# A change to a kernel

A Trainium2 kernel in raw Bass. Each change is traced through the code before it is run; then its result is given, and at the end why.

## The inputs

From the reference program:

~~~python
kernel_name = 'mk_vit_tower_d4_tok_img1024_r4_225faa'
~~~

The reference program's inputs, by name, type and shape:

~~~text
x: float32 [32, 3, 96, 96]
L0_tok_weight: float32 [256, 768]
L0_tok_class_token: float32 [1, 1, 256]
L0_tok_pos_embedding: float32 [1, 1, 256]
L0_attn_Wq: float32 [256, 256]
L0_attn_Wk: float32 [256, 256]
L0_attn_Wv: float32 [256, 256]
L0_attn_u: float32 [16, 16]
L0_attn_v: float32 [16, 16]
L0_attn_Wo: float32 [256, 256]
L0_attn_bo: float32 [256]
L0_ffn_w1: float32 [1024, 256]
L0_ffn_conv_w: float32 [1024, 1, 3]
L0_ffn_conv_b: float32 [1024]
L0_ffn_w2: float32 [256, 1024]
L1_attn_W1: float32 [256, 256]
L1_attn_b1: float32 [256]
L1_attn_W2: float32 [16, 256]
L1_attn_b2: float32 [16]
L1_attn_W3: float32 [16, 256]
L1_attn_b3: float32 [16]
L1_attn_A: float32 [256, 16]
L1_ffn_W1: float32 [4, 256, 1024]
L1_ffn_b1: float32 [4, 1024]
L1_ffn_W2: float32 [4, 1024, 256]
L1_ffn_b2: float32 [4, 256]
L1_ffn_Wu: float32 [256, 1]
L1_ffn_bu: float32 [1]
L2_attn_W_in: float32 [256, 1024]
L2_attn_conv_w: float32 [4, 1, 512]
L2_attn_conv_b: float32 [512]
L2_attn_W_x: float32 [512, 96]
L2_attn_W_dt: float32 [64, 512]
L2_attn_b_dt: float32 [512]
L2_attn_A_log: float32 [512, 16]
L2_attn_D: float32 [512]
L2_attn_W_out: float32 [512, 256]
L2_ffn_router_w: float32 [256, 16]
L2_ffn_gate_w: float32 [16, 256, 256]
L2_ffn_up_w: float32 [16, 256, 256]
L2_ffn_down_w: float32 [16, 256, 256]
L3_attn_w_ln1: float32 [256]
L3_attn_w_ln2: float32 [256]
L3_attn_W_qkvz: float32 [256, 3072]
L3_attn_W_ba: float32 [256, 16]
L3_attn_conv_w: float32 [2048, 4]
L3_attn_dt_bias: float32 [8]
L3_attn_A_log: float32 [8]
L3_attn_gate_norm_w: float32 [128]
L3_attn_W_out: float32 [1024, 256]
L3_attn_W_router: float32 [256, 8]
L3_attn_W_gate_e: float32 [8, 256, 128]
L3_attn_W_up_e: float32 [8, 256, 128]
L3_attn_W_down_e: float32 [8, 128, 256]
L3_ffn_w_ln1: float32 [256]
L3_ffn_Wq: float32 [256, 1024]
L3_ffn_Wkva: float32 [256, 64]
L3_ffn_Wkvb: float32 [32, 512]
L3_ffn_Wo: float32 [1024, 256]
L3_ffn_w_ln2: float32 [256]
L3_ffn_Wgate: float32 [256, 8]
L3_ffn_expert_bias: float32 [8]
L3_ffn_Wg: float32 [8, 256, 128]
L3_ffn_Wu: float32 [8, 256, 128]
L3_ffn_Wd: float32 [8, 128, 256]
L3_ffn_sWg: float32 [1, 256, 128]
L3_ffn_sWu: float32 [1, 256, 128]
L3_ffn_sWd: float32 [1, 128, 256]
~~~

## The kernel

This version passes the check below. Parts that the changes do not touch are left out, as marked.

~~~python
import math
from contextlib import ExitStack
import concourse.bass as bass
import numpy as np
from concourse import mybir
ALU = mybir.AluOpType
ACT = mybir.ActivationFunctionType
F32 = mybir.dt.float32
F32R = mybir.dt.float32r
BF16 = mybir.dt.bfloat16
U32 = mybir.dt.uint32
X = mybir.AxisListType.X
P = 128
B, S, D = 32, 37, 256
G = 3
TT = G * S
NT = 11
T = NT * TT
KC = D // P
NCH = 3
CH = T // NCH
BANK = 512
ROWS = [(0, 96), (96, TT)]
ROUND = 12582912.0
def sems(nc, stack, names):
    made = {n: nc.alloc_semaphore(n) for n in names.split()}
    for sem in made.values():
        nc.gpsimd.nop().then_inc(sem, 1)
    nc.all_engine_barrier()
    stack.callback(lambda: nc.clear_and_free_semaphores(list(made.values())))
    return made
def bufs(nc, stack):
    def sb(name, shape, dt=F32):
        return stack.enter_context(nc.sbuf_tensor(name, shape, dt))
    def ps(name, shape, dt=F32):
        return stack.enter_context(nc.psum_tensor(name, shape, dt))
    return sb, ps
def chain(eng, sem, at=0):
    n = [0]
    def link(ins):
        n[0] += 1
        ins.then_inc(sem, 1)
        eng.wait_ge(sem, at + n[0] + 1)
    link.count = lambda: n[0]
    return link
def flat2(ap):
    return ap.rearrange("p a d -> p (a d)")
def span(i, n):
    return slice(i * n, (i + 1) * n) if isinstance(i, int) else bass.ds(i * n if n > 1 else i, n)
def norm_transpose(nc, name, h, xT, ident, eps, center, w_dram=None, w_plus=0.0, x_tok=None, turn=True,
                   loads=()):
    with ExitStack() as stack:
        sb, ps = bufs(nc, stack)
# ... lines 54 to 61 left out
        half = sb(f"{name}_half", [TT, NT])
# ... lines 63 to 69 left out
        block = stack.enter_context(nc.Block())
        @block.sync
        def _(sp):
            if w_dram is not None:
                sp.dma_start(w[:, :], w_dram).then_inc(s["w_loaded"], 16)
            for dst, src in loads:
                sp.dma_start(dst, src).then_inc(s["loaded"], 16)
            if loads:
                sp.wait_ge(s["loaded"], 16 * len(loads) + 1)
# ... lines 79 to 120 left out
        def _(pool):
            for n, (a, b) in enumerate(halves):
                pool.wait_ge(s["var_ready"], n + 2)
                nc.gpsimd.tensor_tensor(rstd[:, a:b], var[:, a:b], half[:, a:b], ALU.pow).then_inc(s["rstd_ready"], 1)
# ... lines 125 to 161 left out
        sb, ps = bufs(nc, stack)
# ... lines 163 to 169 left out
        ones = sb("tok_ones", [P, P])
# ... lines 171 to 175 left out
        add = sb("tok_addend", [TT, NT, D])
        pos = sb("tok_pos", [TT, D])
        ss = sb("tok_ssb", [TT, NT])
        ms = sb("tok_msb", [TT, NT])
        mx = sb("tok_mx", [TT, NT])
        half = sb("tok_halfb", [TT, NT])
# ... lines 182 to 190 left out
        block = stack.enter_context(nc.Block())
# ... lines 192 to 205 left out
            def squares(g):
                act.wait_ge(s[f"tok_x{g}"], 33)
                for t in range(*parts[g]):
                    if t >= 2:
                        act.wait_ge(s["tok_ss"], t)
                    nc.scalar.activation(junk[:, t % 2, :], x[:, t, :], ACT.Square, accum_out=ss[:, t:t + 1]
                                         ).then_inc(s["tok_ss"], 1)
# ... lines 213 to 329 left out
        sb, ps = bufs(nc, stack)
# ... lines 331 to 360 left out
        pT = sb("a_pTb", [TT, PG, TT])
# ... lines 362 to 367 left out
        block = stack.enter_context(nc.Block())
# ... lines 369 to 432 left out
            def project(i):
                pe.wait_ge(s["a_oT"], i + 2)
                for g in range(PG):
                    m = min(G, H - G * g) * 16
                    last = nc.tensor.matmul(psT[0:TT, 1, 0:D], oT[0:m, g, :], wo[0:m, g, :],
                                            start=(g == 0), stop=(g == PG - 1))
                last.then_inc(s["a_out_mm"], 1)
# ... lines 440 to 622 left out
    SP = S + 2
    with ExitStack() as stack:
        sb, ps = bufs(nc, stack)
# ... lines 626 to 628 left out
        cw = sb("f_cw", [P, FC, 3])
# ... lines 630 to 637 left out
        ones = sb("f_ones_b", [P, P])
# ... lines 639 to 650 left out
        acc = [sb(f"f_acc{u}", [P, B + 1, S]) for u in range(2)]
# ... lines 652 to 661 left out
        block = stack.enter_context(nc.Block())
# ... lines 663 to 676 left out
            def first_tap(c, u):
                act.wait_ge(s["f_hp"], 3 * c + 4)
                act.wait_ge(s["f_silu"], c)
                nc.scalar.activation(acc[u][:, :, :], hp[u][:, :, 0:S], ACT.Identity, scale=flat2(cw[:, span(c, 1), 0:1]),
                                     bias=cb[:, span(c, 1)]).then_inc(s["f_conv1"], 1)
            def silu(c, u):
                act.wait_ge(s["f_conv3"], c + 2)
                nc.scalar.activation(flat2(act1[:, span(c, 1), :]), acc[u][:, :, :].rearrange("p b j -> p (b j)"),
                                     ACT.Silu).then_inc(s["f_silu"], 1)
# ... lines 686 to 867 left out
        _, ps = bufs(nc, stack)
# ... lines 869 to 873 left out
        pp = ps(f"{name}_pp", [P, NBK, BANK])
        block = stack.enter_context(nc.Block())
# ... lines 876 to 887 left out
        def _(dve):
            for m, (a, b) in enumerate(parts):
                dve.wait_ge(s_mm, m + 2)
                nc.vector.tensor_tensor(dst[:, a:b, :],
                                        pp[0:TT, m % NBK, 0:(b - a) * n].rearrange("p (t n) -> p t n", n=n),
                                        bias[:, :].unsqueeze(1).broadcast_to([TT, b - a, n]), ALU.add
                                        ).then_inc(s_done, 1)
def stage_gate1(nc, d, h, xT, ident):
    N = 16
    W = D + 2 * N
    with ExitStack() as stack:
        sb, ps = bufs(nc, stack)
# ... lines 900 to 910 left out
        block = stack.enter_context(nc.Block())
        @block.scalar
        def _(act):
            nc.scalar.activation(e[:, :, :], pre[:, :, 0:D], ACT.Abs).then_inc(s["g_abs"], 1)
            act.wait_ge(s["g_abs"], 2)
            nc.scalar.activation(e[:, :, :], e[:, :, :], ACT.Exp, scale=-1.0).then_inc(s["g_exp"], 1)
            act.wait_ge(s["g_exp"], 2)
            nc.scalar.activation(ln[:, :, :], e[:, :, :], ACT.Ln, bias=1.0).then_inc(s["g_ln"], 1)
# ... lines 919 to 936 left out
        block = stack.enter_context(nc.Block())
        @block.scalar
        def _(act):
            for k in range(KC):
                nc.scalar.activation(xh[:, k, :], xT[:, k, :], ACT.Copy).then_inc(s[f"{name}_high"], 1)
        @block.vector
        def _(dve):
            for k in range(KC):
                dve.wait_ge(s[f"{name}_high"], k + 2)
                nc.vector.tensor_tensor(xl[:, k, :], xT[:, k, :], xh[:, k, :].bitcast(F32), ALU.subtract
                                        ).then_inc(s[f"{name}_low"], 1)
# ... lines 948 to 950 left out
def experts(nc, name, w_dram, w0, gates, xh, xl, h, E, U, FC, gated, up_bias=None):
# ... lines 952 to 956 left out
    WC = BW + (D if biases else 0)
    UP = 3 * FC
# ... lines 959 to 961 left out
    with ExitStack() as stack:
        sb, ps = bufs(nc, stack)
# ... lines 964 to 969 left out
        wh = [sb(f"{name}_whb{u}", [P, WC], F32R) for u in range(U)]
        wl = [sb(f"{name}_wlb{u}", [P, WC], F32R) for u in range(U)]
        HW = (LAG + 1) * 4 * TT if LAG == 1 else T
        hh = sb(f"{name}_hh", [P, FC, HW], F32R)
        hl = sb(f"{name}_hl", [P, FC, HW], F32R)
# ... lines 975 to 981 left out
        block = stack.enter_context(nc.Block())
# ... lines 983 to 1013 left out
        def _(pool):
            with pool.Fori(0, E // U) as i:
                for u in range(U):
                    r, q = raw(i, u)
                    pool.wait_ge(s[f"wh{r}"], q + 2)
                    nc.gpsimd.tensor_tensor(wl[u][:, :], w[r][:, :], wh[u][:, :].bitcast(F32), ALU.subtract
                                            ).then_inc(s[f"split{r}"], 1)
        @block.tensor
        def _(pe):
            def up(i, u, g):
                lo, hi = GROUPS[g]
                N = (hi - lo) * TT
# ... lines 1026 to 1083 left out
        def _(act):
# ... lines 1085 to 1089 left out
            def main(i, u, n):
                g, f = divmod(n, FC)
                lo, hi = GROUPS[g]
                N = (hi - lo) * TT
# ... lines 1094 to 1129 left out
        def _(dve):
# ... lines 1131 to 1148 left out
            def unit(i, u, g, before):
                lo, hi = GROUPS[g]
                N = (hi - lo) * TT
# ... lines 1152 to 1180 left out
def stage_ffn1(nc, d, h, xT, ident):
    E = 4
    with ExitStack() as stack:
        sb, ps = bufs(nc, stack)
# ... lines 1185 to 1200 left out
            def _(act):
                nc.scalar.activation(u[:, :, :], z[:, :, :], ACT.Sigmoid).then_inc(s["e_u"], 1)
# ... lines 1203 to 1218 left out
        xh, xl = (sb(f"e_x{n}", [P, KC, T + 1], F32R) for n in "hl")
# ... lines 1220 to 1236 left out
def stage_scan(nc, d, h, xT, ident):
    DI, R, N, K = 512, 64, 16, 4
    C = DI // P
    SP = S + K - 1
    NB = (B + 1) // NCH
    W = C * CH
    with ExitStack() as stack:
        sb, ps = bufs(nc, stack)
# ... lines 1245 to 1272 left out
            def _(sp):
                sp.wait_ge(s["s_dbl"], NCH + 1)
                for t in range(NCH):
                    for m in range(2):
                        sp.dma_start(bc_dram[t, :, m, :], xdbl[R + m * N:R + (m + 1) * N, t * CH:(t + 1) * CH]
                                     ).then_inc(s["s_bc_out"], 16)
                sp.wait_ge(s["s_bc_out"], 6 * 16 + 1)
# ... lines 1280 to 1307 left out
                def first_tap(c):
                    act.wait_ge(s["s_x"], 3 * c + 4)
                    if c >= 2:
                        act.wait_ge(s["s_xc_done"], c)
                    nc.scalar.activation(acc[c % 2][:, :, :], xp[c % 2][:, :, 0:S], ACT.Identity, scale=cw[:, c, 0:1],
                                         bias=cb[:, c:c + 1]).then_inc(s["s_tap0"], 1)
# ... lines 1314 to 1338 left out
            def _(pool):
                for n in range(2):
                    nc.gpsimd.memset(xp[n][:, :, :], 0.0).then_inc(s["s_edge"], 1)
                for t in range(NCH):
                    pool.wait_ge(s["s_u"], t + 2)
                    lf, ef = (flat2(x[:, t, :, :]) for x in (ln, e))
                    nc.gpsimd.tensor_tensor(lf, lf, ef, ALU.subtract).then_inc(s["s_log"], 1)
# ... lines 1346 to 1398 left out
        with ExitStack() as inner:
            sb2, ps2 = bufs(nc, inner)
            HC, YB, DB = 2, 6, 4
            HW = HC * CH
# ... lines 1403 to 1424 left out
            def slot(t, n):
                bank, half = divmod(n - done[t], 2)
                return po[0:TT, bank, half * D:(half + 1) * D]
            def wide(ap):
# ... lines 1429 to 1450 left out
            def _(act):
                act.wait_ge(s["c_zero"], 2)
                for k, (u, n) in enumerate(at):
# ... lines 1454 to 1456 left out
                    for c in range(HC):
                        last = nc.scalar.activation(da[k % 2][:, c * CH:(c + 1) * CH], delta[:, t, c0 + c, :], ACT.Exp,
                                                    scale=a[:, n, c0 + c:c0 + c + 1])
# ... lines 1460 to 1464 left out
            def _(pool):
# ... lines 1466 to 1475 left out
                def outputs(k):
                    n = at[k][1]
                    pool.wait_ge(s["c_vec"], k + 2)
                    one = wide(st[k % YB][:, :])
# ... lines 1480 to 1489 left out
            def _(pe):
                def project(t, n):
# ... lines 1492 to 1579 left out
def top2_gates(nc, name, logits, gates, iota, ident, E, capacity=None):
    with ExitStack() as stack:
        sb, ps = bufs(nc, stack)
# ... lines 1583 to 1592 left out
        one = sb(f"{name}_one", [2 * E, T])
        pt = ps(f"{name}_pt", [P, NCH, BANK])
        pb = ps(f"{name}_pb", [P, BANK])
        block = stack.enter_context(nc.Block())
        @block.scalar
        def _(act):
            act.wait_ge(s["max"], 2)
            nc.scalar.activation(p[:, :, :], p[:, :, :], ACT.Exp).then_inc(s["exp"], 1)
# ... lines 1601 to 1615 left out
        def _(dve):
            link = chain(dve, s["v"])
            wide = [TT, NT, E]
# ... lines 1619 to 1664 left out
def stage_moe2(nc, d, h, xT, ident):
    E = 16
    capacity = max(1, math.ceil(B * S * 2 / E * 1.25))
    with ExitStack() as stack:
        sb, _ = bufs(nc, stack)
# ... lines 1670 to 1676 left out
        xh, xl = (sb(f"m_x{n}", [P, KC, T + 1], F32R) for n in "hl")
# ... lines 1678 to 1684 left out
def stage_delta(nc, d, h, xT, ident):
    HK, HV, DK, K = 4, 8, 128, 4
    CV = 2 * HK + HV
    NB = (B + 1) // NCH
    SP = S + K - 1
    W2 = HK * TT
    with ExitStack() as stack:
        sb, ps = bufs(nc, stack)
        layer, loads = linear(sb, "dp", d["d_w_ba"], 2 * HV, d["d_b_ba"])
        norm_transpose(nc, "dn", h, xT, ident, 1e-6, False, w_dram=d["d_ln1"], w_plus=1.0, loads=loads)
        ba = sb("d_ba", [TT, NT, 2 * HV])
        projected(nc, "dp", xT, layer, ba)
# ... lines 1697 to 1744 stand in the diff
                act.wait_ge(s["dc_e"], 2)
                nc.scalar.activation(e[:, :, :], e[:, :, :], ACT.Exp, scale=-1.0).then_inc(s["dc_e"], 1)
                act.wait_ge(s["dc_e"], 3)
# ... lines 1748 to 1783 stand in the diff
                link(nc.vector.tensor_scalar(uu[:, :, :], e[:, :, :], 1.0, None, ALU.add))
                link(nc.vector.scalar_tensor_tensor(uu[:, :, :], uu[:, :, :], -1.0, e[:, :, :], ALU.add, ALU.subtract))
                link(nc.vector.tensor_tensor(ln[:, :, :], ln[:, :, :], uu[:, :, :], ALU.subtract))
                link(nc.vector.scalar_tensor_tensor(ln[:, :, :], ba[:, :, HV:], 0.0, ln[:, :, :], ALU.max, ALU.add))
# ... lines 1788 to 1874 stand in the diff
            pd = [ps2(f"da_pd{u}", [P, 2, BANK]) for u in range(2)]
            pk = [ps2(f"da_pk{u}", [P, 2, BANK]) for u in range(2)]
            block = inner.enter_context(nc.Block())
            wide = [TT, HV, TT]
            @block.sync
            def _(sp):
                sp.dma_start(m[:, :, :], d["d_masks"]).then_inc(s["da_in"], 16)
                sp.wait_ge(s["da_bt"], NCH + 1)
                sp.dma_start(b_dram.rearrange("b h i -> h b i"), bT[:, :].rearrange("h (b i) -> h b i", i=S)
                             ).then_inc(s["da_b_out"], 16)
                for i in range(NT):
                    sp.wait_ge(s["da_kept"], i + 2)
                    for q in range(G):
                        at = slice(q * S, (q + 1) * S)
                        for lo, hi in ((0, 32), (32, S)):
                            sp.dma_start(a_dram[i * G + q, :, lo:hi, :].rearrange("h j i -> j h i"),
                                         am[q * S + lo:q * S + hi, i, :, at]).then_inc(s["da_out"], 16)
                sp.wait_ge(s["da_b_out"], 17)
                sp.wait_ge(s["da_out"], NT * G * 2 * 16 + 1)
            @block.gpsimd
            def _(pool):
                pool.wait_ge(s["da_in"], 17)
                for i in range(NT):
                    if i >= 2:
# ... lines 1899 to 1904 stand in the diff
                for n in range(NCH):
# ... lines 1906 to 1912 stand in the diff
                    if i == 1:
                        pe.wait_ge(s["da_bt"], NCH + 1)
                    if i >= 2:
                        pe.wait_ge(s["da_p"], i)
                    for n in (1, 0):
                        for c in range(HK):
# ... lines 1919 to 1930 left out
            def _(act):
# ... lines 1932 to 1936 left out
                for i in range(NT):
                    act.wait_ge(s["da_dec_mm"], i + 2)
                    if i >= 2:
                        act.wait_ge(s["da_p"], i)
                    nc.scalar.activation(ex[i % 2][:, :, :].rearrange("p (o h) x -> p o (h x)", o=2),
                                         pd[i % 2][0:TT, :, 0:W2], ACT.Exp).then_inc(s["da_exp"], 1)
            @block.vector
            def _(dve):
                dve.wait_ge(s["da_in"], 17)
# ... lines 1946 to 1953 stand in the diff
                    dve.wait_ge(s["da_kk_mm"], i + 2)
                    one = ex[i % 2][:, :, :].rearrange("p (c r) x -> p c r x", r=2)
                    kk = [pk[i % 2][0:TT, n, 0:W2].rearrange("p (c x) -> p c x", x=TT).unsqueeze(2).broadcast_to(rep2)
                          for n in range(2)]
                    nc.vector.tensor_tensor(am[:, i, :, :].rearrange("p (c r) x -> p c r x", r=2), one, kk[1], ALU.mult
                                            ).then_inc(s["da_kept"], 1)
                    nc.vector.tensor_tensor(pT[:, i, :, :].rearrange("p (c r) x -> p c r x", r=2), one, kk[0], ALU.mult
                                            ).then_inc(s["da_p"], 1)
                masked(0)
                for i in range(NT):
                    products(i)
                    if i + 1 < NT:
                        masked(i + 1)
        with ExitStack() as inner:
            sb2, ps2 = bufs(nc, inner)
            s = sems(nc, inner, "di_in di_b_in di_zero di_v di_out")
            NG = B * HV // P
# ... lines 1971 to 1989 left out
            def _(pool):
                nc.gpsimd.memset(tT[:, :, :, :], 0.0).then_inc(s["di_zero"], 1)
                nc.gpsimd.memset(mix[:, 0:HV, :], 0.0).then_inc(s["di_zero"], 1)
                pool.wait_ge(s["di_zero"], 3)
            @block.vector
            def _(dve):
# ... lines 1996 to 2003 left out
                for i in range(1, S):
                    half = i // 2 if i >= 16 else 0
                    blocks = [(0, half or i, 0), (half, i, half)][:2 if half else 1]
                    at, ones = 0, []
                    for lo, hi, j in blocks:
                        n = NG * (hi - lo) * (i - j)
                        one = pr[:, at:at + n].rearrange("p (g c j) -> p g c j", g=NG, c=hi - lo)
# ... lines 2011 to 2016 left out
                    for (lo, hi, j), one in zip(blocks, ones):
                        last = nc.vector.tensor_reduce(tT[:, :, lo:hi, i:i + 1].rearrange("p g c a -> p g (c a)"), one,
                                                       X, ALU.add, negate=True)
                    link(last)
# ... lines 2021 to 2027 stand in the diff
            gw = sb2("do_gw", [TT, DK])
            vb = sb2("do_vbb", [TT, HV, DK])
            ub = sb2("do_ub", [TT, HV, DK])
            sq = sb2("do_sqb", [TT, HV, DK])
            ms = sb2("do_msb", [TT, HV])
            half = sb2("do_halfb", [TT, HV])
# ... lines 2034 to 2038 left out
            wide = [TT, HV, DK]
# ... lines 2040 to 2042 left out
            def _(sp):
                sp.dma_start(wz[:, :, :], d["d_w_z"]).then_inc(s["do_w_in"], 16)
                sp.dma_start(gw[:, :], d["d_gw"]).then_inc(s["do_gw_in"], 16)
                for i in range(NT):
                    if i == 1:
                        sp.dma_start(wo[:, :, :], d["d_w_out"]).then_inc(s["do_w_in"], 16)
                    for q in range(G):
                        at = slice(i * TT + q * S, i * TT + (q + 1) * S)
                        for lo, hi in ((0, 32), (32, S)):
                            sp.dma_start(mix[q * S + lo:q * S + hi, 0:HV, at],
                                         t_dram[i * G + q, :, lo:hi, :].rearrange("h i j -> i h j")
                                         ).then_inc(s[f"do_t{i}"], 16)
            @block.gpsimd
            def _(pool):
# ... lines 2057 to 2063 stand in the diff
                    if i:
                        pe.wait_ge(s["do_c"], i)
                    for c in range(HV):
                        last = nc.tensor.transpose(pv[0:TT, c // 4, (c % 4) * DK:(c % 4 + 1) * DK],
                                                   mix[:, 2 * HK + c, i * TT:(i + 1) * TT], ident[:, :])
# ... lines 2069 to 2102 left out
                def project(i, ahead):
                    pe.wait_ge(s["do_c"], i + 2)
                    pe.wait_ge(s["do_z"], i + ahead + 2)
                    for c in range(HV):
                        last = nc.tensor.matmul(pz[0:TT, 0, 0:D], cT[:, c, :], wo[:, c, :], start=(c == 0),
                                                stop=(c == HV - 1))
                    last.then_inc(s["do_out_mm"], 1)
# ... lines 2110 to 2124 left out
            def _(act):
# ... lines 2126 to 2133 left out
                def squares(i):
                    act.wait_ge(s["do_o_mm"], i + 2)
                    act.wait_ge(s["do_ms"], i + 1)
                    nc.scalar.activation(sq[:, :, :], heads(po), ACT.Square).then_inc(s["do_sq"], 1)
# ... lines 2138 to 2152 left out
            def _(dve):
# ... lines 2154 to 2160 left out
                def gate(i):
                    dve.wait_ge(s["do_z"], i + 2)
                    dve.wait_ge(s["do_c_mm"], i + 1)
                    nc.vector.tensor_tensor(core[:, :, :], zs[:, :, :], gw[:, :].unsqueeze(1).broadcast_to(wide),
                                            ALU.mult).then_inc(s["do_g"], 1)
                def mean_square(i):
# ... lines 2167 to 2173 stand in the diff
                    dve.wait_ge(s["do_r"], i + 2)
                    nc.vector.tensor_tensor(core[:, :, :], core[:, :, :], ms[:, :].unsqueeze(2).broadcast_to(wide),
                                            ALU.mult).then_inc(s["do_core"], 1)
                def add(i):
                    dve.wait_ge(s["do_out_mm"], i + 2)
                    nc.vector.tensor_tensor(h[:, i, :], h[:, i, :], pz[0:TT, 0, 0:D], ALU.add).then_inc(s["do_h"], 1)
# ... lines 2180 to 2191 left out
def stage_moe3(nc, d, h, xT, ident):
    with ExitStack() as stack:
        sb, ps = bufs(nc, stack)
        E = 8
# ... lines 2196 to 2202 left out
        xh, xl = (sb(f"d_x{n}", [P, KC, T + 1], F32R) for n in "hl")
        split_x(nc, "dx", xT, xh, xl)
        experts(nc, "de", d["d_w_e"], w0, gates, xh, xl, h, E, 4, 1, True)
def layout_delta(i, o):
# ... lines 2207 to 2209 left out
    o["d_w_ba"] = cols(i["L3_attn_W_ba"], KC)
    o["d_b_ba"] = rep(np.concatenate([np.zeros(8, f), i["L3_attn_dt_bias"]]))
    w = i["L3_attn_W_qkvz"]
    o["d_w_qkv"] = w[:, :2048].reshape(KC, P, 16, P).transpose(2, 1, 0, 3).reshape(16, P, KC * P)
# ... lines 2214 to 2223 stand in the diff
    o["d_masks"] = np.stack([same & (a <= b), same & (a > b), same & (a < b)], 1).astype(f)
    o["d_w_out"] = cols(i["L3_attn_W_out"], 8)
    o["d_gw"] = rep(i["L3_attn_gate_norm_w"])
    o["d_router"] = cols(i["L3_attn_W_router"], KC)
    o["d_w_e"] = np.concatenate([up_cols(i[f"L3_attn_W_{n}_e"]) for n in ("gate", "up", "down")], 2)
def stage_mla(nc, d, h, xT, ident):
    H, HD, NOPE = 16, 64, 32
    C = H * HD // P
    with ExitStack() as stack:
        sb, ps = bufs(nc, stack)
# ... lines 2234 to 2237 left out
        with ExitStack() as inner:
            sb2, ps2 = bufs(nc, inner)
# ... lines 2240 to 2250 left out
            pp = ps2("lp_pp", [P, NCH, BANK])
# ... lines 2252 to 2297 left out
            def _(dve):
                link = chain(dve, s["lp_v"])
                for n, (_, m, _, dst) in enumerate(jobs):
                    one = dst if n else dst[:, :]
# ... lines 2302 to 2314 left out
        with ExitStack() as inner:
            sb2, ps2 = bufs(nc, inner)
            s = sems(nc, inner, "la_in la_zero la_qs la_kx la_lat la_s_mm la_sc la_max la_exp la_sum la_turned la_pT "
                                "la_v_mm la_vc la_mix la_o la_o_mm la_oT la_out_mm la_h la_v")
            QH = 4
            NQ = H // QH
# ... lines 2321 to 2331 left out
            pT = sb2("la_pTb", [TT, H, TT])
# ... lines 2333 to 2341 left out
            def _(sp):
                for dst, src in ((wv[:, :], "l_wv"), (wo[:, :, :], "l_wo"), (neg[:, :], "l_neg")):
                    sp.dma_start(dst, d[src]).then_inc(s["la_in"], 16)
# ... lines 2345 to 2402 left out
            def _(pe):
# ... lines 2404 to 2454 left out
                def project(i):
                    pe.wait_ge(s["la_oT"], i + 2)
                    for n in range(NQ):
                        last = nc.tensor.matmul(psT[0:TT, 1, 0:D], oT[:, n, :], wo[:, n, :], start=(n == 0),
                                                stop=(n == NQ - 1))
                    last.then_inc(s["la_out_mm"], 1)
# ... lines 2461 to 2480 left out
            def _(dve):
# ... lines 2482 to 2497 left out
                def scale(i):
                    dve.wait_ge(s["la_mix"], i + 2)
                    dve.wait_ge(s["la_o_mm"], i + 1)
                    nc.vector.tensor_tensor(o[:, :, :], psM[0:TT, :].rearrange("p (h x) -> p h x", x=NOPE),
                                            inv[:, :].unsqueeze(2).broadcast_to([TT, H, NOPE]), ALU.mult
                                            ).then_inc(s["la_o"], 1)
# ... lines 2504 to 2526 left out
def stage_moe4(nc, d, h, xT, ident):
    with ExitStack() as stack:
        sb, ps = bufs(nc, stack)
        E = 8
# ... lines 2531 to 2536 left out
        one = sb("l_one", [TT, NT, 1])
        projected(nc, "lr", xT, layer, logits)
        top2_gates(nc, "lt", logits, gates, iota, ident, E)
        xh, xl = (sb(f"l_x{n}", [P, KC, T + 1], F32R) for n in "hl")
# ... lines 2541 to 2546 left out
            def _(dve):
                nc.vector.memset(one[:, :, :], 1.0).then_inc(s["l_one_set"], 1)
# ... lines 2549 to 2586 left out
            def _(dve):
                nc.vector.tensor_tensor(h[:, :, :], h[:, :, :], r[:, :, :], ALU.add).then_inc(
                    s[f"{name}_added"], 1)
# ... lines 2590 to 2606 left out
    add = np.zeros((B + 1, S, D), f)
# ... lines 2608 to 2616 left out
        sb, _ = bufs(nc, stack)
        h = sb("h", [TT, NT, D])
        xT = sb("xT", [P, KC, T + 1])
        ident = sb("ident", [P, P])
# ... lines 2621 to 2633 left out
                def _(sp):
                    sp.dma_start(h[:, :, :], h0).then_inc(s["start_h0"], 16)
                    sp.wait_ge(s["start_h0"], 17)
# ... lines 2637 to 2665 left out
~~~

## The check

Each version is built for the chip and then run in the instruction-level simulator with its race detector on. The run must end, and the outputs must be finite and agree with the reference within bounds. A version can fail by a data race, a semaphore race, a deadlock, NaN or inf, wrong values, a read of memory that it has not written, or a refusal by the build. The simulator fills memory that was never written with NaN and refuses most reads of bytes that still belong to an earlier tile.

## Change 1, to the kernel above

~~~diff
--- before.py
+++ after.py
@@ -1697,48 +1697,105 @@
         mix = sb("d_mix", [P, CV, T])
         beta = sb("d_beta", [TT, NT, HV])
         g = sb("d_g", [TT, NT, HV])
-        pT = sb("d_pT", [TT, NT, HV, TT])
         a_dram = nc.dram_tensor("d_a", (B + 1, HV, S, S), F32, kind="Internal").ap()
         t_dram = nc.dram_tensor("d_t", (B + 1, HV, S, S), F32, kind="Internal").ap()
         b_dram = nc.dram_tensor("d_b", (B + 1, HV, S), F32, kind="Internal").ap()
+        rk = sb("d_rk", [TT, NT, HK])
+        rq = sb("d_rq", [TT, NT, HK])
+        rq2 = sb("d_rq2", [TT, NT, HK])
+        bk = sb("d_bk", [TT, NT, HV])
         with ExitStack() as inner:
             sb2, ps2 = bufs(nc, inner)
-            s = sems(nc, inner, "dc_in dc_edge dc_v dc_v2 dc_beta dc_e dc_ln dc_al "
-                                + " ".join(f"dc_w{u} dc_mm{u} dc_x{u} dc_tap{u} dc_taps{u} dc_done{u}" for u in range(2)))
-            v = s
+            s = sems(nc, inner, "dc_in dc_edge dc_xh dc_xl dc_hi dc_lo dc_mm dc_x dc_tap dc_v dc_taps dc_done dc_sq "
+                                "dc_ss_mm dc_ss dc_half dc_r dc_beta dc_e dc_ln dc_al dc_w0 dc_w1")
+            SQ = 4
             w = [sb2(f"dc_wb{u}", [P, KC * P]) for u in range(2)]
+            wh = [sb2(f"dc_wh{u}", [P, KC * P], F32R) for u in range(2)]
+            wl = [sb2(f"dc_wl{u}", [P, KC * P], F32R) for u in range(2)]
+            xh, xl = (sb2(f"dc_x{n}", [P, KC, T + 1], F32R) for n in "hl")
             cw = sb2("dc_cw", [P, CV, K])
             xp = [sb2(f"dc_xp{u}", [P, B + 1, SP]) for u in range(2)]
             acc = [sb2(f"dc_acc{u}", [P, B + 1, S]) for u in range(2)]
+            sq = [sb2(f"dc_sq{u}", [P, T]) for u in range(SQ)]
+            ones = sb2("dc_ones", [P, 1])
             al = sb2("dc_alb", [TT, HV])
             e = sb2("dc_eb", [TT, NT, HV])
             ln = sb2("dc_lnb", [TT, NT, HV])
             uu = sb2("dc_u", [TT, NT, HV])
+            ss = sb2("dc_ssb", [TT, NT, 2 * HK])
+            half = sb2("dc_halfb", [TT, NT, 2 * HK])
             pp = [ps2(f"dc_pp{u}", [P, NCH, BANK]) for u in range(2)]
+            pq = ps2("dc_pq", [P, BANK])
             block = inner.enter_context(nc.Block())
+            NQ = 2 * HK
             @block.sync
             def _(sp):
                 sp.dma_start(al[:, :], d["d_a_log"]).then_inc(s["dc_in"], 16)
                 sp.dma_start(cw[:, :, :], d["d_cw"]).then_inc(s["dc_in"], 16)
-                with sp.Fori(0, CV // 2) as i:
-                    for u in range(2):
-                        sp.wait_ge(v[f"dc_mm{u}"], i + 1)
-                        sp.dma_start(w[u][:, :], d["d_w_qkv"][bass.ds(2 * i + u, 1)].rearrange("a p n -> p (a n)")
-                                     ).then_inc(v[f"dc_w{u}"], 16)
+                for c in range(CV):
+                    if c >= 2:
+                        sp.wait_ge(s["dc_lo"], c)
+                    sp.dma_start(w[c % 2][:, :], d["d_w_qkv"][c]).then_inc(s[f"dc_w{c % 2}"], 16)
             @block.tensor
             def _(pe):
-                with pe.Fori(0, CV // 2) as i:
-                    for u in range(2):
-                        pe.wait_ge(v[f"dc_w{u}"], i * 16 + 17)
-                        pe.wait_ge(v[f"dc_x{u}"], i + 1)
-                        for t in range(NCH):
-                            for k in range(KC):
-                                last = nc.tensor.matmul(pp[u][:, t, 0:CH], w[u][:, k * P:(k + 1) * P],
-                                                        xT[:, k, t * CH:(t + 1) * CH], start=(k == 0),
-                                                        stop=(k == KC - 1))
-                        last.then_inc(v[f"dc_mm{u}"], 1)
+                def project(c):
+                    u = c % 2
+                    pe.wait_ge(s["dc_lo"], c + 2)
+                    if c >= 2:
+                        pe.wait_ge(s["dc_x"], c)
+                    for t in range(NCH):
+                        at, dst = slice(t * CH, t * CH + CH + 1), pp[u][:, t, 0:CH + 1]
+                        for k in range(KC):
+                            w_hi, w_lo = wh[u][:, k * P:(k + 1) * P], wl[u][:, k * P:(k + 1) * P]
+                            nc.tensor.matmul(dst, w_lo, xh[:, k, at], start=(k == 0), stop=False)
+                            nc.tensor.matmul(dst, w_hi, xl[:, k, at], start=False, stop=False)
+                            last = nc.tensor.matmul(dst, w_hi, xh[:, k, at], start=False, stop=(k == KC - 1))
+                    last.then_inc(s["dc_mm"], 1)
+                def square_sums(c):
+                    pe.wait_ge(s["dc_sq"], c + 2)
+                    for t in range(NT):
+                        last = nc.tensor.matmul(pq[0:TT, t * NQ + c:t * NQ + c + 1], sq[c % SQ][:, t * TT:(t + 1) * TT],
+                                                ones[:, :], start=True, stop=True)
+                    last.then_inc(s["dc_ss_mm"], 1)
+                pe.wait_ge(s["dc_xl"], KC + 1)
+                pe.wait_ge(s["dc_half"], 2)
+                for c in range(CV):
+                    project(c)
+                    if 0 <= c - 3 < NQ:
+                        square_sums(c - 3)
             @block.scalar
             def _(act):
+                def high_weights(c):
+                    u = c % 2
+                    if c >= 2:
+                        act.wait_ge(s["dc_mm"], c)
+                    act.wait_ge(s[f"dc_w{u}"], (c // 2 + 1) * 16 + 1)
+                    nc.scalar.activation(wh[u][:, :], w[u][:, :], ACT.Copy).then_inc(s["dc_hi"], 1)
+                def widened(c):
+                    u = c % 2
+                    act.wait_ge(s["dc_mm"], c + 2)
+                    if c >= 2:
+                        act.wait_ge(s["dc_taps"], c)
+                    nc.scalar.activation(xp[u][:, :, K - 1:SP].rearrange("p (t b) j -> p t b j", t=NCH),
+                                         pp[u][:, :, 0:CH].rearrange("p t (b j) -> p t b j", j=S), ACT.Copy
+                                         ).then_inc(s["dc_x"], 1)
+                    act.wait_ge(s["dc_x"], c + 2)
+                    if c >= 2:
+                        act.wait_ge(s["dc_done"], c)
+                    nc.scalar.activation(acc[u][:, :, :], xp[u][:, :, 0:S], ACT.Copy, scale=cw[:, c, 0:1]
+                                         ).then_inc(s["dc_tap"], 1)
+                def silu(c):
+                    act.wait_ge(s["dc_taps"], c + 2)
+                    nc.scalar.activation(mix[:, c, :], flat2(acc[c % 2][:, :, :]), ACT.Silu).then_inc(s["dc_done"], 1)
+                def squares(c):
+                    act.wait_ge(s["dc_done"], c + 2)
+                    if c >= SQ:
+                        act.wait_ge(s["dc_ss_mm"], c - SQ + 2)
+                    nc.scalar.activation(sq[c % SQ][:, :], mix[:, c, :], ACT.Square).then_inc(s["dc_sq"], 1)
+                high_weights(0)
+                for k in range(KC):
+                    nc.scalar.activation(xh[:, k, :], xT[:, k, :], ACT.Copy).then_inc(s["dc_xh"], 1)
+                high_weights(1)
                 act.wait_ge(s["dc_in"], 33)
                 nc.scalar.activation(al[:, :], al[:, :], ACT.Exp).then_inc(s["dc_al"], 1)
                 nc.scalar.activation(e[:, :, :], ba[:, :, HV:], ACT.Abs).then_inc(s["dc_e"], 1)
@@ -1748,36 +1805,36 @@
                 nc.scalar.activation(ln[:, :, :], e[:, :, :], ACT.Ln, bias=1.0).then_inc(s["dc_ln"], 1)
                 nc.scalar.activation(beta[:, :, :], ba[:, :, 0:HV], ACT.Sigmoid).then_inc(s["dc_beta"], 1)
                 act.wait_ge(s["dc_edge"], 3)
-                def first_tap(i, u):
-                    act.wait_ge(v[f"dc_mm{u}"], i + 2)
-                    act.wait_ge(v[f"dc_taps{u}"], i + 1)
-                    nc.scalar.activation(xp[u][:, :, K - 1:SP].rearrange("p (t b) j -> p t b j", t=NCH),
-                                         pp[u][:, :, 0:CH].rearrange("p t (b j) -> p t b j", j=S), ACT.Copy
-                                         ).then_inc(v[f"dc_x{u}"], 1)
-                    act.wait_ge(v[f"dc_x{u}"], i + 2)
-                    act.wait_ge(v[f"dc_done{u}"], i + 1)
-                    nc.scalar.activation(acc[u][:, :, :], xp[u][:, :, 0:S], ACT.Copy,
-                                         scale=flat2(cw[:, span(2 * i + u, 1), 0:1])).then_inc(v[f"dc_tap{u}"], 1)
-                def silu(i, u):
-                    act.wait_ge(v[f"dc_taps{u}"], i + 2)
-                    nc.scalar.activation(flat2(mix[:, span(2 * i + u, 1), :]), flat2(acc[u][:, :, :]), ACT.Silu
-                                         ).then_inc(v[f"dc_done{u}"], 1)
-                first_tap(0, 0)
-                first_tap(0, 1)
-                silu(0, 0)
-                with act.Fori(1, CV // 2) as i:
-                    first_tap(i, 0)
-                    silu(i - 1, 1)
-                    first_tap(i, 1)
-                    silu(i, 0)
-                silu(CV // 2 - 1, 1)
+                for c in range(CV):
+                    widened(c)
+                    if c + 2 < CV:
+                        high_weights(c + 2)
+                    if c:
+                        silu(c - 1)
+                    if 0 <= c - 2 < NQ:
+                        squares(c - 2)
+                silu(CV - 1)
             @block.gpsimd
             def _(pool):
                 for u in range(2):
                     nc.gpsimd.memset(xp[u][:, :, :], 0.0).then_inc(s["dc_edge"], 1)
+                for c in range(CV):
+                    u = c % 2
+                    pool.wait_ge(s["dc_hi"], c + 2)
+                    nc.gpsimd.tensor_tensor(wl[u][:, :], w[u][:, :], wh[u][:, :].bitcast(F32), ALU.subtract
+                                            ).then_inc(s["dc_lo"], 1)
+                pool.wait_ge(s["dc_ss"], 2)
+                nc.gpsimd.tensor_tensor(flat2(ss[:, :, :]), flat2(ss[:, :, :]), flat2(half[:, :, :]), ALU.pow
+                                        ).then_inc(s["dc_r"], 1)
             @block.vector
             def _(dve):
                 link = chain(dve, s["dc_v"])
+                for k in range(KC):
+                    dve.wait_ge(s["dc_xh"], k + 2)
+                    nc.vector.tensor_tensor(xl[:, k, :], xT[:, k, :], xh[:, k, :].bitcast(F32), ALU.subtract
+                                            ).then_inc(s["dc_xl"], 1)
+                nc.vector.memset(half[:, :, :], -0.5)
+                nc.vector.memset(ones[:, :], 1.0).then_inc(s["dc_half"], 1)
                 dve.wait_ge(s["dc_ln"], 2)
                 dve.wait_ge(s["dc_in"], 33)
                 dve.wait_ge(s["dc_al"], 2)
@@ -1788,87 +1845,33 @@
                 link(nc.vector.tensor_tensor(g[:, :, :], ln[:, :, :],
                                              al[:, :].unsqueeze(1).broadcast_to([TT, NT, HV]), ALU.mult))
                 link(nc.vector.tensor_scalar(g[:, :, :], g[:, :, :], -1.0, None, ALU.mult))
-                with dve.Fori(0, CV // 2) as i:
-                    link2 = chain(dve, s["dc_v2"], 4 * i)
-                    for u in range(2):
-                        dve.wait_ge(v[f"dc_tap{u}"], i + 2)
-                        for k in range(1, K):
-                            ins = nc.vector.scalar_tensor_tensor(acc[u][:, :, :], xp[u][:, :, k:k + S],
-                                                                 flat2(cw[:, span(2 * i + u, 1), k:k + 1]), acc[u][:, :, :], ALU.mult, ALU.add)
-                            link2(ins) if k < K - 1 else ins.then_inc(v[f"dc_taps{u}"], 1)
+                for c in range(CV):
+                    u = c % 2
+                    dve.wait_ge(s["dc_tap"], c + 2)
+                    for k in range(1, K):
+                        ins = nc.vector.scalar_tensor_tensor(acc[u][:, :, :], xp[u][:, :, k:k + S], cw[:, c, k:k + 1],
+                                                             acc[u][:, :, :], ALU.mult, ALU.add)
+                        link(ins) if k < K - 1 else ins.then_inc(s["dc_taps"], 1)
+                    if c == NQ + 3:
+                        dve.wait_ge(s["dc_ss_mm"], NQ + 1)
+                        nc.vector.tensor_scalar(flat2(ss[:, :, :]), pq[0:TT, 0:NT * NQ], 1e-6, None, ALU.add
+                                                ).then_inc(s["dc_ss"], 1)
+                dve.wait_ge(s["dc_r"], 2)
+                dve.wait_ge(s["dc_beta"], 2)
+                nc.vector.tensor_copy(rk[:, :, :], ss[:, :, HK:])
+                nc.vector.tensor_tensor(bk[:, :, :].rearrange("p t (c r) -> p t c r", r=2),
+                                        beta[:, :, :].rearrange("p t (c r) -> p t c r", r=2),
+                                        ss[:, :, HK:].unsqueeze(3).broadcast_to([TT, NT, HK, 2]), ALU.mult)
+                link(nc.vector.tensor_scalar(rq[:, :, :], ss[:, :, 0:HK], DK ** -0.5, None, ALU.mult))
+                link(nc.vector.tensor_tensor(rq2[:, :, :], rq[:, :, :], rq[:, :, :], ALU.mult))
+        pT = sb("d_pT", [TT, NT, HV, TT])
         with ExitStack() as inner:
             sb2, ps2 = bufs(nc, inner)
-            s = sems(nc, inner, "dl_in dl_sq dl_sum dl_ss dl_root dl_r dl_bc_mm dl_bc dl_v")
-            sel = sb2("dl_sel", [P, 8, 8])
-            spread = sb2("dl_spread", [8, 8, P])
-            sq = sb2("dl_sqb", [P, 8, T])
-            ss = sb2("dl_ssb", [8, T])
-            root = sb2("dl_rootb", [8, T])
-            r = sb2("dl_rb", [8, T])
-            pp = ps2("dl_pp", [P, 3, BANK])
-            pb = ps2("dl_pb", [P, 4, BANK])
-            block = inner.enter_context(nc.Block())
-            @block.sync
-            def _(sp):
-                sp.dma_start(sel[:, :, :], d["d_sel"]).then_inc(s["dl_in"], 16)
-                sp.dma_start(spread[:, :, :], d["d_spread"]).then_inc(s["dl_in"], 16)
-            @block.scalar
-            def _(act):
-                for c in range(8):
-                    nc.scalar.activation(sq[:, c, :], mix[:, c, :], ACT.Square).then_inc(s["dl_sq"], 1)
-                for t in range(NCH):
-                    at = slice(t * CH, (t + 1) * CH)
-                    act.wait_ge(s["dl_ss"], t + 2)
-                    nc.scalar.activation(root[:, at], ss[:, at], ACT.Sqrt).then_inc(s["dl_root"], 1)
-            @block.tensor
-            def _(pe):
-                pe.wait_ge(s["dl_in"], 33)
-                for c in range(8):
-                    pe.wait_ge(s["dl_sq"], c + 2)
-                    for t in range(NCH):
-                        last = nc.tensor.matmul(pp[0:8, t, 0:CH], sel[:, c, :], sq[:, c, t * CH:(t + 1) * CH],
-                                                start=(c == 0), stop=(c == 7))
-                last.then_inc(s["dl_sum"], 1)
-                for n in range(8 * NCH):
-                    t, c = divmod(n, 8)
-                    if c == 0:
-                        pe.wait_ge(s["dl_r"], t + 2)
-                    if n >= 4:
-                        pe.wait_ge(s["dl_bc"], n - 2)
-                    nc.tensor.matmul(pb[:, n % 4, 0:CH], spread[:, c, :], r[:, t * CH:(t + 1) * CH], start=True,
-                                     stop=True).then_inc(s["dl_bc_mm"], 1)
-            @block.vector
-            def _(dve):
-                link = chain(dve, s["dl_v"])
-                dve.wait_ge(s["dl_sum"], 2)
-                for t in range(NCH):
-                    nc.vector.tensor_scalar(ss[:, t * CH:(t + 1) * CH], pp[0:8, t, 0:CH], 1e-6, None, ALU.add
-                                            ).then_inc(s["dl_ss"], 1)
-                def inverse_root(t):
-                    at = slice(t * CH, (t + 1) * CH)
-                    dve.wait_ge(s["dl_root"], t + 2)
-                    link(nc.vector.reciprocal(r[:, at], root[:, at]))
-                    link(nc.vector.tensor_tensor(root[:, at], ss[:, at], r[:, at], ALU.mult))
-                    link(nc.vector.tensor_tensor(root[:, at], root[:, at], r[:, at], ALU.mult))
-                    link(nc.vector.tensor_scalar(root[:, at], root[:, at], -0.5, 1.5, ALU.mult, ALU.add))
-                    nc.vector.tensor_tensor(r[:, at], r[:, at], root[:, at], ALU.mult).then_inc(s["dl_r"], 1)
-                def scale(t):
-                    for c in range(8):
-                        n = 8 * t + c
-                        dve.wait_ge(s["dl_bc_mm"], n + 2)
-                        at = mix[:, c, t * CH:(t + 1) * CH]
-                        nc.vector.tensor_tensor(at, at, pb[:, n % 4, 0:CH], ALU.mult).then_inc(s["dl_bc"], 1)
-                inverse_root(0)
-                for t in range(NCH):
-                    if t + 1 < NCH:
-                        inverse_root(t + 1)
-                    scale(t)
-        with ExitStack() as inner:
-            sb2, ps2 = bufs(nc, inner)
-            s = sems(nc, inner, "da_in da_gm da_dec_mm da_kk_mm da_exp da_mask da_kept da_p da_out da_bt_mm da_bt "
+            s = sems(nc, inner, "da_in da_gm da_rm da_dec_mm da_kk_mm da_exp da_mask da_kept da_p da_out da_bt_mm da_bt "
                                 "da_b_out")
             m = sb2("da_masks", [TT, 3, TT])
             gm = [sb2(f"da_gmb{u}", [TT, HV, TT]) for u in range(2)]
+            rm = [sb2(f"da_rmb{u}", [TT, HK, TT]) for u in range(2)]
             ex = [sb2(f"da_ex{u}", [TT, HV, TT]) for u in range(2)]
             am = sb2("da_am", [TT, NT, HV, TT])
             bT = sb2("da_bT", [HV, T])
@@ -1899,6 +1902,10 @@
                         pool.wait_ge(s["da_dec_mm"], i)
                     nc.gpsimd.tensor_tensor(gm[i % 2][:, :, :], g[:, i, :].unsqueeze(2).broadcast_to(wide),
                                             m[:, 0:1, :].broadcast_to(wide), ALU.mult).then_inc(s["da_gm"], 1)
+                    if i >= 2:
+                        pool.wait_ge(s["da_mask"], i)
+                    nc.gpsimd.tensor_tensor(rm[i % 2][:, :, :], rk[:, i, :].unsqueeze(2).broadcast_to([TT, HK, TT]),
+                                            m[:, 0:1, :].broadcast_to([TT, HK, TT]), ALU.mult).then_inc(s["da_rm"], 1)
             @block.tensor
             def _(pe):
                 pe.wait_ge(s["da_in"], 17)
@@ -1906,7 +1913,7 @@
                     for t in range(*GROUPS[n]):
                         a = t - GROUPS[n][0]
                         dst = (pd[1][0:HV, n, a * TT:(a + 1) * TT] if n < 2 else pk[1][0:HV, 0, a * TT:(a + 1) * TT])
-                        last = nc.tensor.transpose(dst, beta[:, t, :], ident[0:TT, 0:TT])
+                        last = nc.tensor.transpose(dst, bk[:, t, :], ident[0:TT, 0:TT])
                     last.then_inc(s["da_bt_mm"], 1)
                 for i in range(NT):
                     u = i % 2
@@ -1946,8 +1953,9 @@
                 rep2 = [TT, HK, 2, TT]
                 def masked(i):
                     dve.wait_ge(s["da_exp"], i + 2)
-                    one = ex[i % 2][:, :, :]
-                    nc.vector.tensor_tensor(one, one, m[:, 0:1, :].broadcast_to(wide), ALU.mult
+                    dve.wait_ge(s["da_rm"], i + 2)
+                    one = ex[i % 2][:, :, :].rearrange("p (c r) x -> p c r x", r=2)
+                    nc.vector.tensor_tensor(one, one, rm[i % 2][:, :, :].unsqueeze(2).broadcast_to(rep2), ALU.mult
                                             ).then_inc(s["da_mask"], 1)
                 def products(i):
                     dve.wait_ge(s["da_mask"], i + 2)
@@ -2021,7 +2029,7 @@
         with ExitStack() as inner:
             sb2, ps2 = bufs(nc, inner)
             s = sems(nc, inner, "do_w_in do_gw_in do_v_mm do_vb do_u_mm do_u do_o_mm do_z_mm "
-                                "do_sq do_ms do_r do_z do_g do_core do_c_mm do_c do_out_mm do_h do_v do_half "
+                                "do_sq do_ms do_r do_z do_g do_core do_c_mm do_c do_out_mm do_h do_v do_half do_pow "
                      + " ".join(f"do_t{i}" for i in range(NT)))
             wz = sb2("do_wz", [P, KC, HV * DK])
             wo = sb2("do_wo", [P, HV, D])
@@ -2057,7 +2065,11 @@
                 pool.wait_ge(s["do_half"], 2)
                 for i in range(NT):
                     pool.wait_ge(s["do_ms"], i + 2)
-                    nc.gpsimd.tensor_tensor(ms[:, :], ms[:, :], half[:, :], ALU.pow).then_inc(s["do_r"], 1)
+                    nc.gpsimd.tensor_tensor(ms[:, :], ms[:, :], half[:, :], ALU.pow).then_inc(s["do_pow"], 1)
+                    pool.wait_ge(s["do_pow"], i + 2)
+                    two = ms[:, :].rearrange("p (c r) -> p c r", r=2)
+                    nc.gpsimd.tensor_tensor(two, two, rq[:, i, :].unsqueeze(2).broadcast_to([TT, HK, 2]), ALU.mult
+                                            ).then_inc(s["do_r"], 1)
             @block.tensor
             def _(pe):
                 def turn_v(i):
@@ -2167,7 +2179,11 @@
                     dve.wait_ge(s["do_sq"], i + 2)
                     dve.wait_ge(s["do_core"], i + 1)
                     link(nc.vector.tensor_reduce(ms[:, :], sq[:, :, :], X, ALU.add))
-                    nc.vector.tensor_scalar(ms[:, :], ms[:, :], 1.0 / DK, 1e-6, ALU.mult, ALU.add).then_inc(s["do_ms"], 1)
+                    two = ms[:, :].rearrange("p (c r) -> p c r", r=2)
+                    link(nc.vector.scalar_tensor_tensor(two, two, 1.0 / DK,
+                                                        rq2[:, i, :].unsqueeze(2).broadcast_to([TT, HK, 2]), ALU.mult,
+                                                        ALU.mult))
+                    nc.vector.tensor_scalar(ms[:, :], ms[:, :], 1e-6, None, ALU.add).then_inc(s["do_ms"], 1)
                 def norm(i):
                     dve.wait_ge(s["do_g"], i + 2)
                     link(nc.vector.tensor_tensor(core[:, :, :], core[:, :, :], heads(po), ALU.mult))
@@ -2214,10 +2230,6 @@
     o["d_w_z"] = cols(w[:, 2048:], KC)
     o["d_cw"] = i["L3_attn_conv_w"].reshape(16, P, 4).transpose(1, 0, 2)
     o["d_a_log"] = rep(i["L3_attn_A_log"])
-    eye = np.eye(8, dtype=f)
-    o["d_sel"] = np.broadcast_to(eye, (P, 8, 8))
-    scale = np.where(np.arange(8) < 4, P ** -0.5, 1.0)
-    o["d_spread"] = np.broadcast_to((eye * scale[None]).astype(f)[:, :, None], (8, 8, P))
     a = np.arange(TT)[:, None]
     b = np.arange(TT)[None, :]
     same = a // S == b // S
~~~

### Trace

1. Hunks in order.
   - dc allocations: `pT` moves down. New `rk`, `rq`, `rq2`, `bk`, `wh`, `wl`, `xh`, `xl`, four `sq`, `ones`, `ss`, `half` and bank `pq`. The Fori loops become 16 static chunks with new semaphores.
   - ACT, Pool and DVE parts of dc: split weights, squares, pow, statistics.
   - The dl stage is removed.
   - da: `rm`, `da_rm`, `bk` transposed instead of `beta`, mask multiply by `rm`.
   - do: `do_pow`, a multiply by `rq`, mean square scaled by `rq2`.
   - Host: `d_sel` and `d_spread` are gone.

2. Weight slots. SP waits `dc_lo >= c` before overwriting `w[c % 2]`. The semaphore starts at 1, so c=2 needs one Pool subtraction (chunk 0), and c=15 needs 14 (chunks 0..13). Pool's read follows `dc_hi >= c + 2`, so ACT's read of that slot is over too. `dc_w0` sees 17, 33, up to 129. ACT waits `(c // 2 + 1) * 16 + 1`, which is 17 for c=0 and 129 for c=14. The second DMA on a slot is issued only after the first was waited for, so no two in-flight DMAs share a count.

3. Can `wh` or `wl` be overwritten under a matmul? `high_weights(c)` waits `dc_mm >= c`, so projects 0..c-2 are complete. Pool writes `wl[u]` only after the resulting `dc_hi`, hence after the same event. PE waits `dc_lo >= c + 2` before chunk c. Both buffers are ordered.

4. Shapes of `project`. CH = 407; `at` is 0:408, 407:815, 814:1222. `xh` has T+1 = 1222 columns, so the last slice ends exactly at the edge. The output is 408 fp32 = 1632 B inside a 2048 B bank. Column 407 of each bank is spare, and `widened` reads `0:CH` only. Column 1221 of `xT` is read by the copies; `split_x` in passing stages copies `xT[:, k, :]` whole as well, and the initial writer of `xT` is left out. The slice at 407 starts on an odd element, 4-byte aligned, which satisfies the SBUF page's element-alignment rule for a 4-byte type; the Trainium skill states no stricter float32r rule. `start=(k == 0)` is on the first of six matmuls only, and `stop` on the sixth.

5. PSUM: `pp` takes 6 banks and `pq` 1, seven in all. PE overwrites `pp[u]` after `dc_x >= c`, meaning widened 0..c-2 are done. ACT reads chunk c after `dc_mm >= c + 2`. No bank is shared at once.

6. `square_sums`: output column `t * NQ + c` runs 0..87, each with `start=True, stop=True`. Does a later start destroy an earlier column? The PSUM page says first_mm clears bits, not data, and none of these columns accumulates further. DVE reads `pq[0:TT, 0:88]` at c=11 after `dc_ss_mm >= 9`, which is all eight. PE issues nothing on `pq` after that.

7. Possible deadlock, by hand.
   - Start: ACT does weights 0, the xh copies, weights 1. DVE makes xl, then sets `half` and `ones`. PE passes `dc_xl >= 3` and `dc_half >= 2`.
   - c=0: widened(0), high_weights(2) needing project 0.
   - c=2: widened(2) needs `dc_taps >= 2`, chunk 0 taps; `acc[0]` needs `dc_done >= 2`, silu(0), issued at c=1. Then squares(0).
   - c=3: PE project(3), then square_sums(0) needing squares(0), which ACT issued at c=2 without needing project(3).
   - Middle, c=6: squares(4) waits `dc_ss_mm >= 2`, sum 0, done after project(3).
   - c=9: squares(7) waits for value 5, sums 0..3, issued through project(6). PE runs sum 7 after project(10).
   - DVE at c=11 waits for sum 7, which depends on ACT c=9. The last chunk's silu(15) waits `dc_taps >= 17`, reached.
   
   No cycle appears.

8. Same-engine reads. Taps 1 and 2 use `link`, tap 3 increments `dc_taps`, and the next chunk uses the other `acc`. `half` has no increment of its own, but it precedes the `ones` memset and many linked instructions on the FIFO Vector queue; Pool reads it after `dc_ss >= 2`. The pow writes `ss` in place; DVE waits `dc_r >= 2`. `rq` is linked before `rq2` reads it. `bk` follows `dc_beta >= 2`. Its broadcast operand has three free dims (11, 4, 2), no more than the `kk` operand.

9. Space. dc: `mix` is 16 x 1221 x 4 = 78144 B. The new xh, xl take 19552, sq 19536, xp 10560, acc 9768, weights 6144. With h, xT and the small tensors the sum is near 170 KB. da is the tight one: h+xT+ident 21552, mix 78144, small persistent tensors about 2.5 KB, pT 39072, am 39072, gm 7104, rm 3552, ex 7104, masks 1332, bT 4884, about 204300 B. Against about 208 KiB, about 8.6 KB remains. Any other kernel-long tensor sits in omitted lines. `pT` is entered after the inner stack closes, so the nesting stays last-in first-out.

10. da ordering. Pool's `rm[i % 2]` waits `da_mask >= i`, so masked 0..i-2 are done; at i=2 that is masked(0), at i=10 masked(8). DVE's masked(i) waits `da_rm >= i + 2`. gm(i) comes before that Pool wait, and masked(i-2) needs from Pool only gm and rm up to i-2, so nothing circles. `rk` was written in the previous block, as was `bk`.

11. Is the algebra kept? Masks give row p as the earlier token j and column x as the later i. `ex` times `rm` supplies rk_j. The A term needs beta_i rk_i, and `bT` is now from `bk`. Output rows need rq_i; `pT` lacks it. In do, mean square becomes sum/DK times rq2 plus 1e-6, pow gives the root, and the multiply by rq restores the factor, with DK^-0.5 included. Heads pair as "(c r)", r=2, matching chunks 0..3 for q and 4..7 for k. The right-hand side `vb` must still use plain `beta`. Its line is left out, but `beta` is still held until that stage and its line is unchanged by the diff. The zero fill of `mix[:, 0:HV]` comes after q and k were consumed.

12. do semaphores. Pool pow increments `do_pow`, waits `i + 2`, then multiplies and increments `do_r`, so its own read-after-write is waited for. DVE overwrites `ms` after `do_core >= i + 1`, behind norm(i-1), which waited `do_r`. The new scalar_tensor_tensor is linked before the eps add.

13. Removed names: `v`, `d_sel`, `d_spread`, `eye` and `scale` have no printed remaining user. All new semaphore names are in the lists.

14. Weighing: no fault was met on the printed lines. The riskiest new access is the float32r operand at odd column 407, closed by element alignment and the T+1 width; next is the da space total, then the deferred normalisation, which rests on the unseen `vb` line. The reuse of `wl` is closed by `act.wait_ge(s["dc_mm"], c)`. The forecast is a pass.

Verdict before the run: it passes the check (chance of passing: 84 in 100).

### Result

The version was refused by the build.

~~~text
AssertionError: ran out of SBUF while allocating tensor da_bT (dt.float32[8, 1221]); need 4884B, have 2048B (base=227296, top=229344)
  line 2651, in build: stage(nc, d, h, xT, ident)
  line 2595, in stage: part(nc, d, r, xT, ident)
  line 1877, in stage_delta: bT = sb2("da_bT", [HV, T])
  line 34, in sb: return stack.enter_context(nc.sbuf_tensor(name, shape, dt))
~~~

## Trying a fix

The message says that `da_bT` needs 4884 B while 2048 B remain between base 227296 and top 229344, so 2836 B are missing. `am` takes 11 * 8 * 111 * 4 = 39072 B and was already there. New in this stage are the two `rm` buffers, 2 * 4 * 111 * 4 = 3552 B, and `rk`, `rq`, `rq2`, `bk`, 3 * 176 + 352 = 880 B: 4432 B in all, against a former spare of about 1596 B. Step 9 counted about 199400 B before `bT`; the base is some 27900 B higher, likely the descriptor scratch and a residual tensor `r`. A repair must free 2836 B. One `rm` buffer frees only 1776 B, so both have to go: Vector can multiply `ex` by the mask and then by broadcast `rk`.

~~~diff
--- before.py
+++ after.py
@@ -1872,5 +1872,4 @@
             m = sb2("da_masks", [TT, 3, TT])
             gm = [sb2(f"da_gmb{u}", [TT, HV, TT]) for u in range(2)]
-            rm = [sb2(f"da_rmb{u}", [TT, HK, TT]) for u in range(2)]
             ex = [sb2(f"da_ex{u}", [TT, HV, TT]) for u in range(2)]
             am = sb2("da_am", [TT, NT, HV, TT])
@@ -1903,8 +1902,4 @@
                     nc.gpsimd.tensor_tensor(gm[i % 2][:, :, :], g[:, i, :].unsqueeze(2).broadcast_to(wide),
                                             m[:, 0:1, :].broadcast_to(wide), ALU.mult).then_inc(s["da_gm"], 1)
-                    if i >= 2:
-                        pool.wait_ge(s["da_mask"], i)
-                    nc.gpsimd.tensor_tensor(rm[i % 2][:, :, :], rk[:, i, :].unsqueeze(2).broadcast_to([TT, HK, TT]),
-                                            m[:, 0:1, :].broadcast_to([TT, HK, TT]), ALU.mult).then_inc(s["da_rm"], 1)
             @block.tensor
             def _(pe):
@@ -1954,7 +1949,10 @@
                 def masked(i):
                     dve.wait_ge(s["da_exp"], i + 2)
+                    full = ex[i % 2][:, :, :]
+                    nc.vector.tensor_tensor(full, full, m[:, 0:1, :].broadcast_to(wide), ALU.mult
+                                            ).then_inc(s["da_rm"], 1)
                     dve.wait_ge(s["da_rm"], i + 2)
                     one = ex[i % 2][:, :, :].rearrange("p (c r) x -> p c r x", r=2)
-                    nc.vector.tensor_tensor(one, one, rm[i % 2][:, :, :].unsqueeze(2).broadcast_to(rep2), ALU.mult
+                    nc.vector.tensor_tensor(one, one, rk[:, i, :].unsqueeze(2).unsqueeze(3).broadcast_to(rep2), ALU.mult
                                             ).then_inc(s["da_mask"], 1)
                 def products(i):
~~~

Without `rm` the base falls to about 223744 B, and `da_bT` ends near 228628 B, about 716 B below the top. `da_rm` starts at 1 and Vector raises it once per group, so `i + 2` waits for exactly the mask multiply before `rk` is applied. Pool keeps only `gm`, which removes waits. The risks left are the doubly unsqueezed operand and faults in numbers or ordering that the refused build has hidden. Chance of passing: 82 in 100.

The patched version passed the check.

The run confirms that the block fits without `rm` and that the two multiplies pass; the patched version was not run on a chip. It cures the fault: freeing both `rm` buffers makes the room. The wait on `da_rm` stood already in change 1; Vector now raises that semaphore itself, and the wait orders a needed read-after-write on `ex`. It gives up Pool's precomputed product for one more Vector pass. "both have to go" is too strong: one `gm` buffer also holds 8 x 111 x 4 = 3552 B. The split of the base gap rested partly on left-out lines.

## Why change 1 failed

The rule that decides is the allocator's: an SBUF tensor reserves its bytes per partition on all partitions, however few rows it has, and everything open on an outer stack counts beside it. The Trainium skill's SBUF page gives 224 KiB active per partition on trn2, less 16 KiB of descriptor scratch.

Before the change only the spare room protected this block. With neither `rm` nor the four small tensors, `bT` was the last SBUF tensor and still fitted. Moving `pT` gives nothing back, since it is allocated again before this block.

On a chip. The build refuses this version, so no program exists and nothing reaches a chip.

The trace in hindsight. Step 9 went wrong. It concluded "about 8.6 KB remains", while noting that another kernel-long tensor might exist. The passing kernel prints a sign of one: `nc.vector.tensor_tensor(h[:, :, :], h[:, :, :], r[:, :, :], ALU.add)`. An operand `r` beside `h` likely has its shape, 11 x 256 x 4 = 11264 B.

Adding it to the step's total gives about 215560 B, above the roughly 208 KiB that the step took as its limit. The tensors before `bT` whose shapes are printed come to 199220 B; with 16384 B of scratch and 11264 B for `r` that is 226868 B, 428 B below the reported base. What fills that gap is not shown.

The dc figure "near 170 KB" omits `r` too and becomes about 181 KB, which still fits. Step 14 ranked the da space total only second among the risks and still forecast a pass, when that total was the fault.

To carry over. When a change adds tensors that stay allocated into a block already near the SBUF limit, count every kernel-long tensor that printed operands imply, such as a second residual beside `h`, and charge a tile with few rows its full bytes per partition.
